# A change to a kernel

A Trainium2 kernel in raw Bass. Each change is traced through the code before it is run; then its result is given, and at the end why.

## The inputs

The reference program's inputs, by name, type and shape:

~~~text
L0_attn_x: float32 [4, 1024, 128]
L0_attn_wq: float32 [1, 128, 128]
L0_attn_wk: float32 [1, 128, 128]
L0_attn_wv: float32 [1, 128, 128]
L0_attn_wo: float32 [1, 128, 128]
L0_ffn_gate_weight: float32 [8, 128]
L0_ffn_W1: float32 [8, 128, 512]
L0_ffn_b1: float32 [8, 512]
L0_ffn_W2: float32 [8, 512, 128]
L0_ffn_b2: float32 [8, 128]
L0_ffn_Ws1: float32 [128, 512]
L0_ffn_bs1: float32 [512]
L0_ffn_Ws2: float32 [512, 128]
L0_ffn_bs2: float32 [128]
~~~

## The kernel

This version passes the check below. Parts that the changes do not touch are left out, as marked.

~~~python
from contextlib import ExitStack
import concourse.bass as bass
from concourse import mybir
ALU = mybir.AluOpType
ACT = mybir.ActivationFunctionType
AX = mybir.AxisListType
F32 = mybir.dt.float32
F32R = mybir.dt.float32r
BF16 = mybir.dt.bfloat16
I32 = mybir.dt.int32
P = 128
EPS = 1e-5
# ... lines 13 to 17 left out
RSQRT_MAGIC = 0x5F3759DF
def moe_layer(nc, x_in, wq_in, wk_in, wv_in, wo_in, gate_in, W1_in, b1_in, W2_in, b2_in,
              Ws1_in, bs1_in, Ws2_in, bs2_in, cos_in, sin_in, out):
    B, T, D = x_in.shape
    E, _, F = W1_in.shape
    assert D == P and F % P == 0 and T % 512 == 0
    TB = T // P
    NT = B * TB
    S = B * T
    NF = F // P
    K_TOP = 2 * S
    CH = 512
    NC = S // CH
    NE = E + 1
# ... lines 32 to 39 stand in the diff
    with ExitStack() as ctx:
        def sb(name, shape, dt):
            return ctx.enter_context(nc.sbuf_tensor(name, shape, dt))
        def pb(name, shape, dt):
            return ctx.enter_context(nc.psum_tensor(name, shape, dt))
        def sem(name):
            return ctx.enter_context(nc.semaphore(name))
        ident = sb("ident", [P, P], F32)
        ident_b = sb("ident_b", [P, P], BF16)
        mask_b = sb("mask_b", [P, P], BF16)
        before_b = sb("before_b", [P, P], BF16)
        ones_b = sb("ones_b", [P, P], BF16)
        pick_b = sb("pick_b", [P, E, P], BF16)
        costab = sb("costab", [P, T], F32)
        sintab = sb("sintab", [P, T], F32)
        w4 = sb("w4", [P, 4, D], F32)
        wvo = sb("wvo", [P, 3, D], F32)
        wp = sb("wp", [P, D], F32)
        rows = sb("rows", [NROWS, P], F32)
        cols = sb("cols", [P, NROWS], F32)
        gw_hi = sb("gw_hi", [P, P], F32R)
# ... lines 61 to 80 stand in the diff
        ra = sb("ra", [P, E, NT], F32)
        rb = sb("rb", [P, E, NT], F32)
        pow2 = sb("pow2", [P, E, NT], I32)
        rs = sb("rs", [P, 2, NT], F32)
        bit = sb("bit", [P, 32], I32)
        found = sb("found", [P, 1], I32)
        cand = sb("cand", [P, 1], I32)
        flag = sb("flag", [P, 1], I32)
        count_b = sb("count_b", [P, 1], BF16)
        count_f = sb("count_f", [P, 2], F32)
        eq_b = sb("eq_b", [P, E * NT], BF16)
        zeros = sb("zeros", [P, E * NT], F32)
        g_parts = sb("g_parts", [P, NT, 3, E], BF16)
        gT = sb("gT", [P, S], BF16)
        lgT = sb("lgT", [P, T], F32)
        w_raw = sb("w_raw", [P, 2, 2 * F], F32)
        w_hi = sb("w_hi", [P, 2, 2 * F], F32R)
        w_lo = sb("w_lo", [P, 2, 2 * F], F32R)
        h = [prob[:].rearrange("p a (f c) -> p (a f) c", c=CH), probT[:].rearrange("p a (f t) c -> p (a f) (t c)", f=2)]
        h_hi = sb("h_hi", [P, 2, NF, CH], F32R)
# ... lines 101 to 108 stand in the diff
        hbank = [big[f // 2][:, (f % 2) * 512:(f % 2) * 512 + 512] for f in range(NF)]
        s_w = sem("attention_weights_loaded")
        s_x = sem("x_loaded")
# ... lines 112 to 120 stand in the diff
        s_max = sem("row_max_ready")
        s_prob = sem("probs_ready")
        s_turn = sem("probs_turned")
        s_probT = sem("turned_probs_copied")
        s_att = sem("attention_tile_summed")
        s_x2 = sem("attention_added")
        s_hi2 = sem("normed2_hi_ready")
        s_lo2 = sem("normed2_lo_ready")
        s_lg = sem("logits_copied")
        s_lgT = sem("logits_turned")
        s_lgc = sem("logits_by_token_ready")
        s_gw = sem("gate_weight_ready")
        s_raw = sem("expert_weights_loaded")
        s_whi = sem("expert_weights_hi_ready")
# ... lines 135 to 141 left out
        s_gbank = sem("gate_rows_spread")
        s_gbc = sem("gate_rows_copied")
        s_gated = sem("expert_step_gated")
        s_acc = sem("expert_step_added")
        s_cnt = sem("count_ready")
        s_tot = sem("count_summed")
        s_gp = sem("gate_parts_ready")
        s_gt = sem("gate_parts_turned")
        s_gTc = sem("gate_parts_copied")
        s_fin = sem("result_turned")
        s_res = sem("result_added")
        s_out = sem("result_stored")
        s_dve = sem("vector_chain")
        s_pool0 = sem("pool_chain")
# ... lines 156 to 168 stand in the diff
            def w1_of(e):
                return W1_in[bass.ds(e, 1), :, :].rearrange("a d f -> d (a f)")
            def w2_of(e):
                return W2_in[bass.ds(e, 1), :, :].rearrange("a (c p) d -> p (a c) d", p=P)
            load_expert(0, Ws1_in, Ws2_in.rearrange("(c p) d -> p c d", p=P))
            sp.wait_ge(s_raw, 32)
            load_expert(1, w1_of(0), w2_of(0))
            with nc.sync.Fori(0, E // 2 - 1) as ep:
                for par in range(2):
                    sp.wait_ge(s_wlo, ep * 2 + (par + 2))
                    load_expert(par, w1_of(ep * 2 + (par + 1)), w2_of(ep * 2 + (par + 1)))
            sp.wait_ge(s_wlo, E)
            load_expert(0, w1_of(E - 1), w2_of(E - 1))
            for b in range(B):
                sp.wait_ge(s_res, b + 1)
                sp.dma_start(out[b, :, :].rearrange("(t p) d -> p t d", p=P),
                             x2[:, b * TB:(b + 1) * TB, :]).then_inc(s_out, 16)
            sp.wait_ge(s_out, 16 * B)
        @block.gpsimd
        def _(pool):
            g = nc.gpsimd
            n = [0]
            def then(ins):
                n[0] += 1
                ins.then_inc(s_pool0, 1)
                pool.wait_ge(s_pool0, n[0])
            then(g.memset(ident[:], 0.0))
            then(g.affine_select(out=ident[:], in_=ident[:], compare_op=ALU.not_equal, fill=1.0, base=0,
                                 pattern=[[-1, P]], channel_multiplier=1))
            g.tensor_copy(ident_b[:], ident[:]).then_inc(s_const, 1)
            then(g.memset(mask_b[:], 0.0))
            g.affine_select(out=mask_b[:], in_=mask_b[:], compare_op=ALU.is_ge, fill=MASKED, base=0,
                            pattern=[[-1, P]], channel_multiplier=1).then_inc(s_const, 1)
            g.memset(ones_b[:], 1.0).then_inc(s_const, 1)
            then(g.memset(before_b[:], 0.0))
            g.affine_select(out=before_b[:], in_=before_b[:], compare_op=ALU.is_ge, fill=1.0, base=0,
                            pattern=[[-1, P]], channel_multiplier=1).then_inc(s_const, 1)
            then(g.memset(pick_b[:], 0.0))
            for part in range(3):
                then(g.affine_select(out=pick_b[:], in_=pick_b[:], compare_op=ALU.not_equal, fill=1.0,
                                     base=-part * E, pattern=[[-1, E], [0, P]], channel_multiplier=1))
            g.memset(gw_hi[:].bitcast(F32), 0.0).then_inc(s_const, 1)
            g.memset(gw_lo[:].bitcast(F32), 0.0).then_inc(s_const, 1)
# ... lines 212 to 223 stand in the diff
                                ALU.subtract).then_inc(s_wlo, 1)
            def accumulate(done, c, par):
                pool.wait_ge(s_gated, done + 1)
                o = outT[:, bass.ds(c * CH, CH)]
                g.tensor_tensor(o, o, gated[:, par, :], ALU.add).then_inc(s_acc, 1)
            split_weights(0, 1)
            split_weights(1, 2)
            pool.wait_ge(s_acc, 2)
            with nc.gpsimd.Fori(0, NC // 2) as cp:
                for j in range(2):
                    accumulate(cp * 2 + j, cp * 2 + j, j)
            def expert(e, par, split):
                for j in range(2):
                    accumulate(e * NC + j, j, j)
                if split:
                    split_weights(1 - par, e + 2)
                with nc.gpsimd.Fori(1, NC // 2) as cp:
                    for j in range(2):
                        accumulate(e * NC + (cp * 2 + j), cp * 2 + j, j)
            with nc.gpsimd.Fori(0, E // 2 - 1) as ep:
                expert(ep * 2 + 1, 1, True)
                expert(ep * 2 + 2, 0, True)
            expert(E - 1, 1, True)
            expert(E, 0, False)
        @block.scalar
        def _(act):
            a = nc.scalar
            H = D // 2
            for j, w in ((0, wq_in), (2, wk_in)):
                w = w.rearrange("h m d -> m (h d)")
                act.dma_start(w4[:, j, :], w).then_inc(s_w, 16)
                act.dma_start(w4[:, j + 1, 0:H], w[:, H:D]).then_inc(s_w, 16)
                act.dma_start(w4[:, j + 1, H:D], w[:, 0:H]).then_inc(s_w, 16)
# ... lines 257 to 262 left out
            act.dma_start(rows[ROWS_GW:NROWS, :], gate_in).then_inc(s_w, 16)
            act.dma_start(costab[:], cos_in).then_inc(s_w, 16)
            act.dma_start(sintab[:], sin_in).then_inc(s_w, 16)
            act.wait_ge(s_w, 15 * 16)
            a.mul(w4[:, 0:2, :], w4[:, 0:2, :], QK_SCALE).then_inc(s_act0, 1)
            act.wait_ge(s_pe0, 1)
            a.copy(wvo[:, 1, :], turn[0][:, 0:P]).then_inc(s_act0, 1)
            act.wait_ge(s_pe0, 2)
            a.copy(cols[:], turn[1][:, 0:NROWS]).then_inc(s_act0, 1)
            act.wait_ge(s_act0, 3)
            act.wait_ge(s_const, 6)
            a.copy(gw_hi[:, 0:E], cols[:, ROWS_GW:NROWS]).then_inc(s_act0, 1)
            act.wait_ge(s_pe0, 3)
            a.copy(wp[:], turn[0][:, 0:P]).then_inc(s_act0, 1)
# ... lines 277 to 307 stand in the diff
                for f in range(NF):
                    act.wait_ge(s_h, s * NF + (f + 1))
                    if after:
                        act.wait_ge(s_hilo, s * 2 + (f // 2 - 3))
                    a.activation(h[par][:, f, :], hbank[f], ACT.Gelu_apprx_tanh,
                                 bias=bias[:, f:f + 1]).then_inc(s_gelu, 1)
                if gates:
                    act.wait_ge(s_gbank, s + (1 - NC))
                    act.wait_ge(s_gated, s - 1)
                    a.copy(gate_bc[:, par, :], summ[0][:]).then_inc(s_gbc, 1)
            position(0, 0, cols[:, 0:NF], False, after=False)
            position(1, 1, cols[:, 0:NF], False, after=False)
            with nc.scalar.Fori(1, NC // 2) as cp:
                for j in range(2):
                    position(cp * 2 + j, j, cols[:, 0:NF], False)
            def expert(e, par, split):
                bias = bias_now[:, par, :]
                a.copy(bias, cols[:, bass.ds(e * NF, NF)]).then_inc(s_bias, 1)
                act.wait_ge(s_bias, e)
                position(e * NC, 0, bias, True)
                position(e * NC + 1, 1, bias, True)
# ... lines 329 to 331 left out
                with nc.scalar.Fori(1, NC // 2) as cp:
                    for j in range(2):
                        position(e * NC + (cp * 2 + j), j, bias, True)
            with nc.scalar.Fori(0, E // 2 - 1) as ep:
                expert(ep * 2 + 1, 1, True)
                expert(ep * 2 + 2, 0, True)
            expert(E - 1, 1, True)
            expert(E, 0, False)
        @block.tensor
        def _(pe):
            t = nc.tensor
            pe.wait_ge(s_const, 9)
            pe.wait_ge(s_w, 15 * 16)
            t.transpose(turn[0][:, 0:P], wvo[:, 0, :], ident[:]).then_inc(s_pe0, 1)
            t.transpose(turn[1][:, 0:NROWS], rows[:], ident[0:NROWS, 0:NROWS]).then_inc(s_pe0, 1)
# ... lines 347 to 424 stand in the diff
                return m
            def hidden(c, s, w, f, first=False):
                if not first:
                    pe.wait_ge(s_gelu, s * NF + (f + 1 - NF))
                at = bass.ds(c * CH, CH)
                split_products(hbank[f], w, f * P, (xT_hi[:, at], xT_lo[:, at]), True, True).then_inc(s_h, 1)
            def output(s, w, par, f):
                if f % 2 == 0:
                    pe.wait_ge(s_hilo, s * 2 + (f // 2 + 1))
                m = split_products(turn[par][:], w, F + f * P, (h_hi[:, par, f, :], h_lo[:, par, f, :]),
                                   f == 0, f == NF - 1)
                if f == NF - 1:
                    m.then_inc(s_y, 1)
            pe.wait_ge(s_wlo, 1)
            for f in range(NF):
                hidden(0, 0, 0, f, first=True)
            def count(n):
                pe.wait_ge(s_cnt, n)
                t.matmul(summ[1][:, 0:1], ones_b[:], count_b[:], start=True, stop=True).then_inc(s_tot, 1)
            with nc.tensor.Fori(0, NBIT // 10) as r:
# ... lines 445 to 465 left out
            t.matmul(summ[0][:, 0:E * NT], before_b[:], eq_b[:], start=True, stop=True)
            t.matmul(summ[0][:, E * NT:2 * E * NT], ones_b[:], eq_b[:], start=True, stop=True).then_inc(s_tot, 1)
            pe.wait_ge(s_gp, 1)
            for n in range(4):
                if n >= 2:
                    pe.wait_ge(s_gTc, n - 1)
                for i in range(NT // 4):
                    m = t.transpose(summ[n % 2][0:3 * E, :].bitcast(BF16)[:, i * P:(i + 1) * P],
                                    g_parts[:, n * (NT // 4) + i, :, :].rearrange("p a e -> p (a e)"), ident_b[:])
                m.then_inc(s_gt, 1)
            def position(e, c, s, w, par, w_before):
# ... lines 477 to 479 left out
                t.matmul(summ[0][:], pick_b[:, bass.ds(e - 1, 1), :].rearrange("p a m -> p (a m)"),
                         gT[:, bass.ds(c * CH, CH)], start=True, stop=True).then_inc(s_gbank, 1)
                for f in range(NF):
                    output(s - 1, w_before, 1 - par, f)
            def expert(e, w):
# ... lines 485 to 487 left out
                with nc.tensor.Fori(1, NC // 2) as cp:
                    for j in range(2):
                        position(e, cp * 2 + j, e * NC + (cp * 2 + j), w, j, w)
            with nc.tensor.Fori(0, E // 2) as ep:
# ... lines 492 to 495 left out
            for b in range(B):
                if b == 0:
                    pe.wait_ge(s_gelu, NE * NC * NF)
                pe.wait_ge(s_acc, 2 + NC * E + 2 * (b + 1))
                if b >= 2:
                    pe.wait_ge(s_res, b - 1)
                for i in range(TB):
                    m = t.transpose(big[b % 2][:, i * P:(i + 1) * P],
                                    outT[:, (b * TB + i) * P:(b * TB + i + 1) * P], ident[:])
                m.then_inc(s_fin, 1)
        @block.vector
        def _(dve):
            vec = nc.vector
            class Chain:
                def __init__(self, base):
                    self.base, self.n = base, 0
                def then(self, ins):
                    self.n += 1
                    ins.then_inc(s_dve, 1)
                    dve.wait_ge(s_dve, self.base + self.n)
            start = Chain(0)
            for n in range(NBIT):
                m = vec.memset(bit[:, n:n + 1], 1 << (NBIT - 1 - n))
            start.then(m)
            start.then(vec.memset(found[:], 0))
            dve.wait_ge(s_act0, 4)
            vec.tensor_tensor(gw_lo[:, 0:E], cols[:, ROWS_GW:NROWS], gw_hi[:, 0:E].bitcast(F32),
# ... lines 523 to 592 stand in the diff
                vec.tensor_copy(h_hi[:, par, fs, :], h[par][:, fs, :]).then_inc(s_hp, 1)
            def lo_part(s, par, half):
                dve.wait_ge(s_hp, s * 2 + (half + 1))
                fs = slice(2 * half, 2 * half + 2)
                vec.tensor_tensor(h_lo[:, par, fs, :], h[par][:, fs, :], h_hi[:, par, fs, :].bitcast(F32),
                                  ALU.subtract).then_inc(s_hilo, 1)
            def gate(s, e, par, slot):
                dve.wait_ge(s_y, s + 1)
                dve.wait_ge(s_acc, s + 1)
                vec.scalar_tensor_tensor(gated[:, par, :], turn[par][:], cols[:, bass.ds(ROWS_B2 + e, 1)],
                                         gate_bc[:, slot, :], ALU.add, ALU.mult).then_inc(s_gated, 1)
            chain = Chain(base)
            hi_part(0, 0, 0)
# ... lines 606 to 608 left out
            dve.wait_ge(s_lgc, B)
            by_token = "p e t -> p t e"
            def spread(v_):
                return v_.unsqueeze(1).to_broadcast([P, E, NT])
            chain.then(vec.tensor_reduce(rs[:, 0, :], lg[:].rearrange(by_token), AX.X, ALU.max))
            chain.then(vec.tensor_tensor(ra[:], lg[:], spread(rs[:, 0, :]), ALU.subtract))
            chain.then(vec.tensor_scalar(ra[:], ra[:], -100.0, None, ALU.max))
            chain.then(vec.tensor_scalar(rb[:], ra[:], LOG2E, ROUND, ALU.mult, ALU.add))
            chain.then(vec.tensor_scalar(rb[:], rb[:], ROUND, -127.0, ALU.subtract, ALU.max))
            chain.then(vec.tensor_scalar(pow2[:], rb[:], 127.0, 8388608.0, ALU.add, ALU.mult))
            chain.then(vec.scalar_tensor_tensor(ra[:], rb[:], -LN2_HI, ra[:], ALU.mult, ALU.add))
            chain.then(vec.scalar_tensor_tensor(ra[:], rb[:], -LN2_LO, ra[:], ALU.mult, ALU.add))
            fact = [1.0, 1.0, 2.0, 6.0, 24.0, 120.0, 720.0, 5040.0]
            chain.then(vec.tensor_scalar(rb[:], ra[:], 1.0 / fact[7], None, ALU.mult))
            for d in range(6, 0, -1):
                chain.then(vec.scalar_tensor_tensor(rb[:], rb[:], 1.0 / fact[d], ra[:], ALU.add, ALU.mult))
            chain.then(vec.scalar_tensor_tensor(rb[:], rb[:], 1.0, pow2[:].bitcast(F32), ALU.add, ALU.mult))
            chain.then(vec.tensor_reduce(rs[:, 0, :], rb[:].rearrange(by_token), AX.X, ALU.add))
            chain.then(vec.reciprocal(rs[:, 1, :], rs[:, 0, :]))
            chain.then(vec.tensor_tensor(lg[:], rb[:], spread(rs[:, 1, :]), ALU.mult))
            flat = "p e t -> p (e t)"
            scores, ra_ = lg[:].rearrange(flat), ra[:].rearrange(flat)
            def bit_try(n, chain):
                b_n = bit[:, bass.ds(n, 1)]
                chain.then(vec.tensor_tensor(cand[:], found[:], b_n, ALU.bitwise_or))
                vec.tensor_scalar(ra_, scores, cand[:].bitcast(F32), None, ALU.is_ge, ALU.add,
                                  accum_out=count_b[:]).then_inc(s_cnt, 1)
            def bit_keep(n, chain):
                dve.wait_ge(s_tot, n + 1)
                chain.then(vec.tensor_scalar(flag[:], summ[1][:, 0:1], float(K_TOP), bit[:, bass.ds(n, 1)],
                                             ALU.is_ge, ALU.mult))
                chain.then(vec.tensor_tensor(found[:], found[:], flag[:], ALU.bitwise_or))
            base += chain.n
            with nc.vector.Fori(0, NBIT // 10) as r:
                chain = Chain(r * 30 + base)
                for j in range(2):
                    s, par = r * 2 + (1 + j), (1 + j) % 2
                    for n, work in enumerate((hi_part, lo_part, hi_part, lo_part, None)):
# ... lines 647 to 652 left out
                assert chain.n == 30
            chain = Chain(base + 3 * NBIT)
            limit = found[:].bitcast(F32)
            vec.tensor_scalar(ra_, scores, limit, None, ALU.is_gt, ALU.add, accum_out=count_b[:]).then_inc(s_cnt, 1)
            vec.tensor_scalar(eq_b[:], scores, limit, None, ALU.is_equal).then_inc(s_cnt, 1)
# ... lines 658 to 662 left out
            before, inside = summ[0][:, 0:E * NT], summ[0][:, E * NT:2 * E * NT]
            chain.then(vec.tensor_tensor_scan(ra_, inside, zeros[:], 0.0, ALU.add, ALU.add))
            chain.then(vec.tensor_tensor(ra_, ra_, inside, ALU.subtract))
            chain.then(vec.tensor_tensor(ra_, ra_, before, ALU.add))
            chain.then(vec.tensor_copy(count_f[:, 0:1], summ[1][:, 0:1]))
            chain.then(vec.tensor_scalar(ra_, ra_, count_f[:, 0:1], float(K_TOP), ALU.add, ALU.is_lt))
            chain.then(vec.tensor_tensor(ra_, ra_, eq_b[:], ALU.mult))
            chain.then(vec.scalar_tensor_tensor(ra_, scores, limit, ra_, ALU.is_gt, ALU.add))
            chain.then(vec.tensor_tensor(ra_, ra_, scores, ALU.mult))
            part = [g_parts[:, :, n, :].rearrange("p t e -> p e t") for n in range(3)]
            chain.then(vec.tensor_copy(part[0], ra[:]))
            chain.then(vec.tensor_tensor(rb[:], ra[:], part[0], ALU.subtract))
            chain.then(vec.tensor_copy(part[1], rb[:]))
            chain.then(vec.tensor_tensor(ra[:], rb[:], part[1], ALU.subtract))
            vec.tensor_copy(part[2], ra[:]).then_inc(s_gp, 1)
            for n in range(4):
                dve.wait_ge(s_gt, n + 1)
                m = vec.tensor_copy(gT[0:3 * E, n * (S // 4):(n + 1) * (S // 4)],
                                    summ[n % 2][0:3 * E, :].bitcast(BF16))
# ... lines 682 to 684 left out
            def position(e, s, par, first):
# ... lines 686 to 688 left out
                if not first:
# ... lines 690 to 694 left out
            def expert(e):
                position(e, e * NC, 0, True)
                position(e, e * NC + 1, 1, False)
                with nc.vector.Fori(1, NC // 2) as cp:
                    for j in range(2):
                        position(e, e * NC + (cp * 2 + j), j, False)
            with nc.vector.Fori(0, E // 2) as ep:
# ... lines 702 to 704 left out
            gate(NE * NC - 1, E, 1, 1)
            for b in range(B):
                dve.wait_ge(s_fin, b + 1)
                o = x2[:, b * TB:(b + 1) * TB, :].rearrange("p t d -> p (t d)")
                vec.tensor_tensor(o, o, big[b % 2][:], ALU.add).then_inc(s_res, 1)
def rotation_tables(T, D, base=10000.0):
    import numpy as np
    half = D // 2
    freqs = np.power(np.float32(base), -np.arange(half, dtype=np.float32) / np.float32(half)).astype(np.float32)
    angles = (freqs[:, None] * np.arange(T, dtype=np.float32)[None, :]).astype(np.float32)
# ... lines 715 to 718 left out
def kernel(**inputs):
# ... lines 720 to 724 left out
    B, T, D = arrays['L0_attn_x'].shape
    arrays['cos'], arrays['sin'] = rotation_tables(T, D)
    args = [nc.dram_tensor(name, a.shape, mybir.dt.from_np(a.dtype), kind="ExternalInput").ap()
            for name, a in arrays.items()]
    args.append(nc.dram_tensor("out", (B, T, D), F32, kind="ExternalOutput").ap())
# ... lines 730 to 732 left out
~~~

## The check

Each version is built for the chip and then run in the instruction-level simulator with its race detector on. The run must end, and the outputs must be finite and agree with the reference within bounds. A version can fail by a data race, a semaphore race, a deadlock, NaN or inf, wrong values, a read of memory that it has not written, or a refusal by the build. The simulator fills memory that was never written with NaN and refuses most reads of bytes that still belong to an earlier tile.

## Change 1, to the kernel above

~~~diff
--- before.py
+++ after.py
@@ -32,8 +32,7 @@
     QK_SCALE = 1.0 / D
     NBIT = 30
     assert NC == 8 and E % 2 == 0 and TB == 8 and NBIT == 5 * (NC - 2)
-    RING = TB + 8
-    R_XN, R_Q, R_QS, R_K, R_KS, R_V, R_S, R_XN2, R_LG = 0, 1, 2, 3, 4, 5, 6, 6 + TB, 7 + TB
+    ORDER = [TB - 1 - n // 2 if n % 2 == 0 else n // 2 for n in range(TB)]
     TURNS = sum((i + 4) // 4 for i in range(TB))
     ROWS_B1, ROWS_B2, ROWS_GW = 0, NE * NF, NE * NF + NE
     NROWS = ROWS_GW + E
@@ -61,20 +60,24 @@
         gw_lo = sb("gw_lo", [P, P], F32R)
         x2 = sb("x2", [P, NT, D], F32)
         xn = sb("xn", [P, TB, D], F32)
+        xn2 = sb("xn2", [P, TB, D], F32)
         xnT = sb("xnT", [P, T], F32)
         q = sb("q", [P, T], F32)
         k = sb("k", [P, T], F32)
-        qk_sin = sb("qk_sin", [P, T], F32)
         v = sb("v", [P, TB, D], F32)
         prob = sb("prob", [P, 2, T], F32)
         probT = sb("probT", [P, 2, TB, P], F32)
         neg_max = sb("neg_max", [P, TB], F32)
         row_sum = sb("row_sum", [P, TB], F32)
         row_inv = sb("row_inv", [P, TB], F32)
-        stats = sb("stats", [P, TB, 6], F32)
-        mv = sb("mv", [P, TB, 2], F32)
-        nw = sb("nw", [P, 4, TB], F32)
-        nwi = sb("nwi", [P, TB], I32)
+        stats = sb("stats", [P, NT, 6], F32)
+        mv = sb("mv", [P, NT, 2], F32)
+        stats2 = sb("stats2", [P, TB, 6], F32)
+        mv2 = sb("mv2", [P, TB, 2], F32)
+        inv1 = sb("inv1", [P, NT], F32)
+        inv2 = sb("inv2", [P, TB], F32)
+        nw = sb("nw", [P, 3, NT], F32)
+        nwi = sb("nwi", [P, NT], I32)
         xT_hi = sb("xT_hi", [P, S], F32R)
         xT_lo = sb("xT_lo", [P, S], F32R)
         lg = sb("lg", [P, E, NT], F32)
@@ -101,8 +104,10 @@
         h_lo = sb("h_lo", [P, 2, NF, CH], F32R)
         bias_now = sb("bias_now", [P, 2, NF], F32)
         gate_bc = sb("gate_bc", [P, 2, CH], F32)
+        nothing_v = sb("nothing_v", [P, 1], F32)
         gated = sb("gated", [P, 2, CH], F32)
         outT = sb("outT", [P, S], F32)
+        q_cos, q_sin, k_cos, k_sin = (outT[:, n * T:(n + 1) * T] for n in range(4))
         big = [pb(f"big{i}", [P, 1024], F32) for i in range(2)]
         turn = [pb(f"turn{i}", [P, 512], F32) for i in range(2)]
         summ = [pb(f"summ{i}", [P, 512], F32) for i in range(2)]
@@ -112,9 +117,16 @@
         s_const = sem("constants_ready")
         s_pe0 = sem("setup_products_done")
         s_act0 = sem("setup_copies_done")
-        s_xn = sem("normed_ready")
-        s_big = sem("scores_slot_filled")
-        s_xnT = sem("normed_turned")
+        s_xr = sem("x_of_later_batches_loaded")
+        s_xn = sem("normed1_ready")
+        s_xn2 = sem("normed2_ready")
+        s_xnp = sem("normed1_turned")
+        s_xnT = sem("normed1_turned_copied")
+        s_xn2p = sem("normed2_turned")
+        s_proj = sem("projection_summed")
+        s_vp = sem("values_summed")
+        s_lgp = sem("logits_summed")
+        s_s = sem("scores_summed")
         s_rot = sem("rotation_part_ready")
         s_qk = sem("query_or_key_ready")
         s_v = sem("values_ready")
@@ -156,13 +168,9 @@
         block = ctx.enter_context(nc.Block())
         @block.sync
         def _(sp):
-            def load_batch(b):
-                sp.dma_start(x2[:, bass.ds(b * TB, TB), :],
-                             x_in[bass.ds(b, 1), :, :].rearrange("a (t p) d -> p (a t) d", p=P)).then_inc(s_x, 16)
-            load_batch(0)
-            with nc.sync.Fori(1, B) as b:
-                sp.wait_ge(s_x, b * 16)
-                load_batch(b)
+            sp.dma_start(x2[:, 0:TB, :], x_in[0, :, :].rearrange("(t p) d -> p t d", p=P)).then_inc(s_x, 16)
+            sp.dma_start(x2[:, TB:NT, :],
+                         x_in[1:B, :, :].rearrange("b (t p) d -> p (b t) d", p=P)).then_inc(s_xr, 16)
             def load_expert(par, w1, w2):
                 sp.dma_start(w_raw[:, par, 0:F], w1).then_inc(s_raw, 16)
                 sp.dma_start(w_raw[:, par, F:2 * F].rearrange("p (c d) -> p c d", d=D), w2).then_inc(s_raw, 16)
@@ -212,12 +220,16 @@
             g.memset(gT[:].bitcast(F32), 0.0).then_inc(s_const, 1)
             g.memset(gate_bc[:, 1, :], 1.0).then_inc(s_const, 1)
             g.memset(zeros[:], 0.0).then_inc(s_const, 1)
+            def add_query(b):
+                pool.wait_ge(s_rot, b * 4 + 2)
+                g.tensor_tensor(q[:], q_cos, q_sin, ALU.add).then_inc(s_qk, 1)
+            add_query(0)
+            with nc.gpsimd.Fori(0, B - 1) as b:
+                pool.wait_ge(s_s, b * TB + TB)
+                add_query(b + 1)
+            pool.wait_ge(s_qk, 2 * B)
             for half in range(2):
                 g.memset(outT[:, half * (S // 2):(half + 1) * (S // 2)], 0.0).then_inc(s_acc, 1)
-            with nc.gpsimd.Fori(0, B) as b:
-                for j, t in enumerate((q, k)):
-                    pool.wait_ge(s_rot, b * 4 + (2 * j + 2))
-                    g.tensor_tensor(t[:], t[:], qk_sin[:], ALU.add).then_inc(s_qk, 1)
             def split_weights(par, n_whi):
                 pool.wait_ge(s_whi, n_whi)
                 g.tensor_tensor(w_lo[:, par, :], w_raw[:, par, :], w_hi[:, par, :].bitcast(F32),
@@ -277,31 +289,50 @@
             def split_weights(par, n_raw):
                 act.wait_ge(s_raw, n_raw)
                 a.copy(w_hi[:, par, :], w_raw[:, par, :]).then_inc(s_whi, 1)
-            with nc.scalar.Fori(0, B) as b:
-                act.wait_ge(s_big, b * RING + (R_XN + 1))
-                a.copy(xnT[:], big[R_XN % 2][:]).then_inc(s_xnT, 1)
-                act.wait_ge(s_big, b * RING + (R_V + 1))
-                a.copy(v[:].rearrange("p t d -> p (t d)"), big[R_V % 2][:]).then_inc(s_v, 1)
+            def turn_copy(b):
+                act.wait_ge(s_xnp, b + 1)
+                a.copy(xnT[:], big[1][:]).then_inc(s_xnT, 1)
+            def hi_copy(b):
+                act.wait_ge(s_xn2p, b + 1)
+                a.copy(xT_hi[:, bass.ds(b * T, T)], big[1][:]).then_inc(s_hi2, 1)
+            def logits_copy(b):
+                act.wait_ge(s_lgp, b + 1)
+                a.copy(lgT[:], big[1][:]).then_inc(s_lg, 1)
+            def exps(b, n):
+                i = ORDER[n]
+                act.wait_ge(s_max, b * TB + (n + 1))
+                a.activation(prob[:, n % 2, 0:(i + 1) * P], big[0][:, 0:(i + 1) * P], ACT.Exp,
+                             bias=neg_max[:, i:i + 1], accum_out=row_sum[:, i:i + 1]).then_inc(s_prob, 1)
+            def batch(b, post, prep):
+                exps(b, 0)
+                act.wait_ge(s_vp, b + 1)
+                a.copy(v[:].rearrange("p t d -> p (t d)"), big[1][:]).then_inc(s_v, 1)
                 used = 0
-                for i in range(TB + 1):
-                    if i < TB:
-                        n = (i + 1) * P
-                        act.wait_ge(s_max, b * TB + (i + 1))
-                        a.activation(prob[:, i % 2, 0:n], big[(R_S + i) % 2][:, 0:n], ACT.Exp,
-                                     bias=neg_max[:, i:i + 1],
-                                     accum_out=row_sum[:, i:i + 1]).then_inc(s_prob, 1)
-                    if i:
-                        j = i - 1
-                        if j >= 2:
-                            act.wait_ge(s_att, b * TB + (j - 1))
-                        for lo in range(0, j + 1, 4):
-                            m = min(4, j + 1 - lo)
-                            act.wait_ge(s_turn, b * TURNS + (used + 1))
-                            a.copy(probT[:, j % 2, lo:lo + m, :].rearrange("p t c -> p (t c)"),
-                                   turn[used % 2][:, 0:m * P]).then_inc(s_probT, 1)
-                            used += 1
-                act.wait_ge(s_big, b * RING + (R_XN2 + 1))
-                a.copy(xT_hi[:, bass.ds(b * T, T)], big[R_XN2 % 2][:]).then_inc(s_hi2, 1)
+                for n in range(TB):
+                    i = ORDER[n]
+                    if n >= 2:
+                        act.wait_ge(s_att, b * TB + (n - 1))
+                    for lo in range(0, i + 1, 4):
+                        m = min(4, i + 1 - lo)
+                        act.wait_ge(s_turn, b * TURNS + (used + 1))
+                        a.copy(probT[:, n % 2, lo:lo + m, :].rearrange("p t c -> p (t c)"),
+                               turn[used % 2][:, 0:m * P]).then_inc(s_probT, 1)
+                        used += 1
+                    if n + 1 < TB:
+                        exps(b, n + 1)
+                    if n == 0 and prep:
+                        turn_copy(b + 1)
+                    if n == 1 and post:
+                        hi_copy(b - 1)
+                    if n == 6 and post:
+                        logits_copy(b - 1)
+            turn_copy(0)
+            batch(0, False, True)
+            with nc.scalar.Fori(1, B - 1) as b:
+                batch(b, True, True)
+            batch(B - 1, True, False)
+            hi_copy(B - 1)
+            logits_copy(B - 1)
             split_weights(0, 32)
             split_weights(1, 64)
             def position(s, par, bias, gates, after=True):
@@ -347,78 +378,115 @@
             pe.wait_ge(s_act0, 2)
             t.matmul(turn[0][:, 0:P], wvo[:, 1, :], wvo[:, 2, :], start=True, stop=True).then_inc(s_pe0, 1)
             pe.wait_ge(s_act0, 5)
-            with nc.tensor.Fori(0, B) as b:
+            def turn_normed(b):
                 for i in range(TB):
-                    pe.wait_ge(s_xn, b * (2 * TB) + (i + 1))
-                    m = t.transpose(big[R_XN % 2][:, i * P:(i + 1) * P], xn[:, i, :], ident[:])
-                m.then_inc(s_big, 1)
-                pe.wait_ge(s_xnT, b + 1)
-                for use, w in ((R_Q, 0), (R_QS, 1), (R_K, 2), (R_KS, 3)):
-                    if use >= R_Q + 2:
-                        pe.wait_ge(s_rot, b * 4 + (use - R_Q - 1))
-                    for c in range(T // 512):
-                        m = t.matmul(big[use % 2][:, c * 512:(c + 1) * 512], w4[:, w, :],
-                                     xnT[:, c * 512:(c + 1) * 512], start=True, stop=True)
-                    m.then_inc(s_big, 1)
-                pe.wait_ge(s_rot, b * 4 + 3)
+                    pe.wait_ge(s_xn, b * TB + (i + 1))
+                    m = t.transpose(big[1][:, i * P:(i + 1) * P], xn[:, i, :], ident[:])
+                m.then_inc(s_xnp, 1)
+            def turn_normed2(b):
                 for i in range(TB):
-                    m = t.matmul(big[R_V % 2][:, i * P:(i + 1) * P], xnT[:, i * P:(i + 1) * P], wp[:],
+                    pe.wait_ge(s_xn2, b * TB + (i + 1))
+                    m = t.transpose(big[1][:, i * P:(i + 1) * P], xn2[:, i, :], ident[:])
+                m.then_inc(s_xn2p, 1)
+            def project(w, slot):
+                for c in range(T // 512):
+                    m = t.matmul(big[slot][:, c * 512:(c + 1) * 512], w4[:, w, :],
+                                 xnT[:, c * 512:(c + 1) * 512], start=True, stop=True)
+                m.then_inc(s_proj, 1)
+            def values():
+                for i in range(TB):
+                    m = t.matmul(big[1][:, i * P:(i + 1) * P], xnT[:, i * P:(i + 1) * P], wp[:],
                                  start=True, stop=True)
-                m.then_inc(s_big, 1)
-                def scores(i):
-                    if i == 0:
-                        pe.wait_ge(s_qk, b * 2 + 2)
-                    elif i == 1:
-                        pe.wait_ge(s_v, b + 1)
-                    else:
-                        pe.wait_ge(s_prob, b * TB + (i - 1))
-                    slot = big[(R_S + i) % 2]
-                    n = (i + 1) * P
-                    for c in range(0, n, 512):
-                        m = min(512, n - c)
-                        t.matmul(slot[:, c:c + m], q[:, i * P:(i + 1) * P], k[:, c:c + m],
-                                 start=True, stop=(c + m < n))
-                    t.matmul(slot[:, i * P:n], ident_b[:], mask_b[:], start=False, stop=True).then_inc(s_big, 1)
+                m.then_inc(s_vp, 1)
+            def logits(b):
+                for c in range(T // 512):
+                    at = bass.ds(b * T + c * 512, 512)
+                    for n, (gg, xx) in enumerate(((gw_hi, xT_hi), (gw_hi, xT_lo), (gw_lo, xT_hi))):
+                        m = t.matmul(big[1][:, c * 512:(c + 1) * 512], gg[:], xx[:, at],
+                                     start=(n == 0), stop=(n == 2))
+                m.then_inc(s_lgp, 1)
+            def turn_logits(b):
+                pe.wait_ge(s_lg, b + 1)
+                for i in range(TB):
+                    m = t.matmul(summ[0][:, 256 + i * E:256 + (i + 1) * E], lgT[:, i * P:(i + 1) * P],
+                                 ident[:, 0:E], start=True, stop=True)
+                m.then_inc(s_lgT, 1)
+            def scores(b, n):
+                i = ORDER[n]
+                for c in range(0, (i + 1) * P, 512):
+                    m = min(512, (i + 1) * P - c)
+                    t.matmul(big[0][:, c:c + m], q[:, i * P:(i + 1) * P], k[:, c:c + m],
+                             start=True, stop=(c + m < (i + 1) * P))
+                t.matmul(big[0][:, i * P:(i + 1) * P], ident_b[:], mask_b[:],
+                         start=False, stop=True).then_inc(s_s, 1)
+            def batch(b, post, prep):
+                pe.wait_ge(s_qk, b * 2 + 2)
+                scores(b, 0)
+                values()
                 used = 0
-                scores(0)
-                for i in range(TB):
-                    if i + 1 < TB:
-                        scores(i + 1)
-                    pe.wait_ge(s_prob, b * TB + (i + 1))
+                for n in range(TB):
+                    i = ORDER[n]
+                    pe.wait_ge(s_prob, b * TB + (n + 1))
                     first = used
                     for lo in range(0, i + 1, 4):
                         if used >= 2:
                             pe.wait_ge(s_probT, b * TURNS + (used - 1))
                         for j in range(lo, min(lo + 4, i + 1)):
                             m = t.transpose(turn[used % 2][:, (j - lo) * P:(j - lo + 1) * P],
-                                            prob[:, i % 2, j * P:(j + 1) * P], ident[:])
+                                            prob[:, n % 2, j * P:(j + 1) * P], ident[:])
                         m.then_inc(s_turn, 1)
                         used += 1
-                    if i >= 2:
-                        pe.wait_ge(s_x2, b * TB + (i - 1))
+                    if n + 1 < TB:
+                        scores(b, n + 1)
+                    if n == 0:
+                        pe.wait_ge(s_v, b + 1)
+                    if n >= 2:
+                        pe.wait_ge(s_x2, b * TB + (n - 1))
                     for j in range(i + 1):
                         if j % 4 == 0:
                             pe.wait_ge(s_probT, b * TURNS + (first + j // 4 + 1))
-                        m = t.matmul(summ[i % 2][:, 0:P], probT[:, i % 2, j, :], v[:, j, :],
+                        m = t.matmul(summ[n % 2][:, 0:P], probT[:, n % 2, j, :], v[:, j, :],
                                      start=(j == 0), stop=(j == i))
                     m.then_inc(s_att, 1)
-                for i in range(TB):
-                    pe.wait_ge(s_xn, b * (2 * TB) + (TB + i + 1))
-                    m = t.transpose(big[R_XN2 % 2][:, i * P:(i + 1) * P], xn[:, i, :], ident[:])
-                m.then_inc(s_big, 1)
-                pe.wait_ge(s_hi2, b + 1)
-                pe.wait_ge(s_lo2, b + 1)
-                for c in range(T // 512):
-                    at = bass.ds(b * T + c * 512, 512)
-                    for n, (gg, xx) in enumerate(((gw_hi, xT_hi), (gw_hi, xT_lo), (gw_lo, xT_hi))):
-                        m = t.matmul(big[R_LG % 2][:, c * 512:(c + 1) * 512], gg[:], xx[:, at],
-                                     start=(n == 0), stop=(n == 2))
-                m.then_inc(s_big, 1)
-                pe.wait_ge(s_lg, b + 1)
-                for i in range(TB):
-                    m = t.matmul(summ[0][:, i * E:(i + 1) * E], lgT[:, i * P:(i + 1) * P], ident[:, 0:E],
-                                 start=True, stop=True)
-                m.then_inc(s_lgT, 1)
+                    if n == 0 and prep:
+                        turn_normed(b + 1)
+                    if n == 1 and post:
+                        if prep:
+                            pe.wait_ge(s_xnT, b + 2)
+                        turn_normed2(b - 1)
+                    if 2 <= n < 6 and prep:
+                        if n == 2:
+                            pe.wait_ge(s_xnT, b + 2)
+                            if post:
+                                pe.wait_ge(s_lo2, b)
+                        else:
+                            pe.wait_ge(s_rot, b * 4 + (2 + n - 1))
+                        project(n - 2, 1)
+                    if n == 6 and post:
+                        pe.wait_ge(s_hi2, b)
+                        pe.wait_ge(s_lo2, b)
+                        if prep:
+                            pe.wait_ge(s_rot, b * 4 + 8)
+                        logits(b - 1)
+                if post:
+                    turn_logits(b - 1)
+            turn_normed(0)
+            pe.wait_ge(s_xnT, 1)
+            project(0, 0)
+            project(1, 1)
+            pe.wait_ge(s_rot, 1)
+            project(2, 0)
+            pe.wait_ge(s_rot, 2)
+            project(3, 1)
+            batch(0, False, True)
+            with nc.tensor.Fori(1, B - 1) as b:
+                batch(b, True, True)
+            batch(B - 1, True, False)
+            turn_normed2(B - 1)
+            pe.wait_ge(s_hi2, B)
+            pe.wait_ge(s_lo2, B)
+            logits(B - 1)
+            turn_logits(B - 1)
             def split_products(out_ap, w, at, xs, first, last):
                 for n, (ww, xx) in enumerate(((w_hi, xs[0]), (w_hi, xs[1]), (w_lo, xs[0]))):
                     m = t.matmul(out_ap, ww[:, w, at:at + P], xx, start=(first and n == 0), stop=(last and n == 2))
@@ -523,70 +591,119 @@
                               ALU.subtract).then_inc(s_gw, 1)
             def tile_of(b, i):
                 return x2[:, bass.ds(b * TB + i, 1), :].rearrange("p a d -> p (a d)")
-            def normalise(b, chain):
-                vec.memset(nw[:, 3, 0:1], 0.0)
-                for i in range(TB):
+            NEWTON = 3 + 3 * 3
+            def inverse_root(out, var, n, chain):
+                w, y, z = nw[:, 0, 0:n], nw[:, 1, 0:n], nw[:, 2, 0:n]
+                chain.then(vec.tensor_scalar(w, var, EPS, None, ALU.add))
+                chain.then(vec.tensor_scalar(nwi[:, 0:n], w.bitcast(I32), 1, None, ALU.logical_shift_right))
+                chain.then(vec.tensor_scalar(y.bitcast(I32), nwi[:, 0:n], -1.0, float(RSQRT_MAGIC), ALU.mult, ALU.add))
+                for r in range(3):
+                    chain.then(vec.tensor_tensor(z, y, w, ALU.mult))
+                    chain.then(vec.scalar_tensor_tensor(z, z, -0.5, y, ALU.mult, ALU.mult))
+                    if r < 2:
+                        chain.then(vec.scalar_tensor_tensor(y, z, 1.5, y, ALU.add, ALU.mult))
+                return vec.scalar_tensor_tensor(out, z, 1.5, y, ALU.add, ALU.mult)
+            def statistics(tiles, chain):
+                for i in tiles:
+                    m = vec.bn_stats(stats[:, i, :], x2[:, i, :])
+                chain.then(m)
+                for i in tiles:
                     m = vec.bn_aggr(mv[:, i, :], stats[:, i, :])
                 chain.then(m)
-                w, y, z = nw[:, 0, :], nw[:, 1, :], nw[:, 2, :]
-                chain.then(vec.tensor_scalar(w, mv[:, :, 1], EPS, None, ALU.add))
-                chain.then(vec.tensor_scalar(nwi[:], w.bitcast(I32), 1, None, ALU.logical_shift_right))
-                chain.then(vec.tensor_scalar(y.bitcast(I32), nwi[:], -1.0, float(RSQRT_MAGIC), ALU.mult, ALU.add))
-                for _ in range(3):
-                    chain.then(vec.tensor_tensor(z, y, w, ALU.mult))
-                    chain.then(vec.scalar_tensor_tensor(z, z, -0.5, y, ALU.mult, ALU.mult))
-                    chain.then(vec.scalar_tensor_tensor(y, z, 1.5, y, ALU.add, ALU.mult))
+            def rotate(j, slot, n):
+                dve.wait_ge(s_proj, n)
+                vec.tensor_tensor((q_cos, q_sin, k_cos, k_sin)[j], big[slot][:], (costab, sintab)[j % 2][:],
+                                  ALU.mult).then_inc(s_rot, 1)
+            def add_key(b):
+                dve.wait_ge(s_rot, b * 4 + 4)
+                vec.tensor_tensor(k[:], k_cos, k_sin, ALU.add).then_inc(s_qk, 1)
+            def row_max(b, n):
+                i = ORDER[n]
+                dve.wait_ge(s_s, b * TB + (n + 1))
+                vec.tensor_reduce(neg_max[:, i:i + 1], big[0][:, 0:(i + 1) * P], AX.X, ALU.max,
+                                  negate=True).then_inc(s_max, 1)
+            def statistics2(b, chain):
                 for i in range(TB):
-                    vec.tensor_scalar(xn[:, i, :], tile_of(b, i), mv[:, i, 0:1], nw[:, 1, i:i + 1],
-                                      ALU.subtract, ALU.mult).then_inc(s_xn, 1)
-            LINKS = 2 * (1 + 1 + 3 + 9) + TB
-            first = start.n
-            with nc.vector.Fori(0, B) as b:
-                chain = Chain(b * LINKS + first)
-                dve.wait_ge(s_x, b * 16 + 16)
+                    m = vec.bn_aggr(mv2[:, i, :], stats2[:, i, :])
+                chain.then(m)
+                chain.then(inverse_root(inv2[:], mv2[:, :, 1], TB, chain))
+            def scale1(b):
                 for i in range(TB):
-                    m = vec.bn_stats(stats[:, i, :], tile_of(b, i))
-                chain.then(m)
-                normalise(b, chain)
-                for use, dst, tab in ((R_Q, q, costab), (R_QS, qk_sin, sintab),
-                                      (R_K, k, costab), (R_KS, qk_sin, sintab)):
-                    dve.wait_ge(s_big, b * RING + (use + 1))
-                    if use == R_KS:
-                        dve.wait_ge(s_qk, b * 2 + 1)
-                    vec.tensor_tensor(dst[:], big[use % 2][:], tab[:], ALU.mult).then_inc(s_rot, 1)
-                def row_max(i):
-                    dve.wait_ge(s_big, b * RING + (R_S + i + 1))
-                    vec.tensor_reduce(neg_max[:, i:i + 1], big[(R_S + i) % 2][:, 0:(i + 1) * P], AX.X, ALU.max,
-                                      negate=True).then_inc(s_max, 1)
-                row_max(0)
+                    vec.tensor_scalar(xn[:, i, :], tile_of(b, i), mv[:, bass.ds(b * TB + i, 1), 0],
+                                      inv1[:, bass.ds(b * TB + i, 1)], ALU.subtract, ALU.mult).then_inc(s_xn, 1)
+            def scale2(b):
                 for i in range(TB):
-                    if i + 1 < TB:
-                        row_max(i + 1)
-                    if i:
-                        dve.wait_ge(s_x2, b * TB + i)
-                    dve.wait_ge(s_prob, b * TB + (i + 1))
-                    chain.then(vec.reciprocal(row_inv[:, i:i + 1], row_sum[:, i:i + 1]))
-                    dve.wait_ge(s_att, b * TB + (i + 1))
-                    vec.scalar_tensor_tensor(tile_of(b, i), summ[i % 2][:, 0:P], row_inv[:, i:i + 1],
-                                             tile_of(b, i), ALU.mult, ALU.add).then_inc(s_x2, 1)
-                    if i:
-                        vec.bn_stats(stats[:, i - 1, :], tile_of(b, i - 1))
-                dve.wait_ge(s_x2, b * TB + TB)
-                vec.memset(nw[:, 3, 0:1], 0.0)
-                chain.then(vec.bn_stats(stats[:, TB - 1, :], tile_of(b, TB - 1)))
-                normalise(b, chain)
-                assert chain.n == LINKS, chain.n
-                dve.wait_ge(s_big, b * RING + (R_XN2 + 1))
+                    vec.tensor_scalar(xn2[:, i, :], tile_of(b, i), mv2[:, i, 0:1], inv2[:, i:i + 1],
+                                      ALU.subtract, ALU.mult).then_inc(s_xn2, 1)
+            def low_part(b):
+                dve.wait_ge(s_xn2p, b + 1)
                 dve.wait_ge(s_hi2, b + 1)
                 at = bass.ds(b * T, T)
-                vec.tensor_tensor(xT_lo[:, at], big[R_XN2 % 2][:], xT_hi[:, at].bitcast(F32),
-                                  ALU.subtract).then_inc(s_lo2, 1)
-                dve.wait_ge(s_big, b * RING + (R_LG + 1))
-                vec.tensor_copy(lgT[:], big[R_LG % 2][:]).then_inc(s_lg, 1)
+                vec.tensor_tensor(xT_lo[:, at], big[1][:], xT_hi[:, at].bitcast(F32), ALU.subtract).then_inc(s_lo2, 1)
+            def logits_by_token(b):
                 dve.wait_ge(s_lgT, b + 1)
                 vec.tensor_copy(lg[:, :, bass.ds(b * TB, TB)],
-                                summ[0][:, 0:TB * E].rearrange("p (t e) -> p e t", e=E)).then_inc(s_lgc, 1)
-            base = first + B * LINKS
+                                summ[0][:, 256:256 + TB * E].rearrange("p (t e) -> p e t", e=E)).then_inc(s_lgc, 1)
+            def batch(b, post, prep, chain):
+                row_max(b, 0)
+                if prep:
+                    dve.wait_ge(s_xnp, b + 1)
+                    scale1(b + 1)
+                if post:
+                    statistics2(b - 1, chain)
+                for n in range(TB):
+                    i = ORDER[n]
+                    if n + 1 < TB:
+                        row_max(b, n + 1)
+                    if n == 0 and post:
+                        scale2(b - 1)
+                    if n == 2 and post:
+                        low_part(b - 1)
+                    if 3 <= n < 7 and prep:
+                        rotate(n - 3, 1, b * 4 + (4 + n - 2))
+                    if n == 7 and prep:
+                        dve.wait_ge(s_s, b * TB + TB)
+                        add_key(b + 1)
+                    if n:
+                        dve.wait_ge(s_x2, b * TB + n)
+                    dve.wait_ge(s_prob, b * TB + (n + 1))
+                    chain.then(vec.reciprocal(row_inv[:, i:i + 1], row_sum[:, i:i + 1]))
+                    dve.wait_ge(s_att, b * TB + (n + 1))
+                    vec.scalar_tensor_tensor(tile_of(b, i), summ[n % 2][:, 0:P], row_inv[:, i:i + 1],
+                                             tile_of(b, i), ALU.mult, ALU.add).then_inc(s_x2, 1)
+                    if n:
+                        vec.bn_stats(stats2[:, ORDER[n - 1], :], tile_of(b, ORDER[n - 1]))
+                dve.wait_ge(s_x2, b * TB + TB)
+                vec.memset(nothing_v[:], 0.0)
+                chain.then(vec.bn_stats(stats2[:, ORDER[TB - 1], :], tile_of(b, ORDER[TB - 1])))
+                vec.memset(nothing_v[:], 0.0)
+                if post:
+                    logits_by_token(b - 1)
+            dve.wait_ge(s_x, 16)
+            statistics(range(TB), start)
+            start.then(inverse_root(inv1[:, 0:TB], mv[:, 0:TB, 1], TB, start))
+            scale1(0)
+            dve.wait_ge(s_xr, 16)
+            statistics(range(TB, NT), start)
+            for j in range(4):
+                rotate(j, j % 2, j + 1)
+            add_key(0)
+            m = inverse_root(inv1[:, TB:NT], mv[:, TB:NT, 1], NT - TB, start)
+            start.then(m)
+            batch(0, False, True, start)
+            LINKS = 1 + NEWTON + TB + 1
+            first = start.n
+            with nc.vector.Fori(1, B - 1) as b:
+                chain = Chain((b - 1) * LINKS + first)
+                batch(b, True, True, chain)
+                assert chain.n == LINKS, chain.n
+            chain = Chain(first + LINKS * (B - 2))
+            batch(B - 1, True, False, chain)
+            statistics2(B - 1, chain)
+            scale2(B - 1)
+            low_part(B - 1)
+            logits_by_token(B - 1)
+            base = chain.base + chain.n
             def hi_part(s, par, half):
                 dve.wait_ge(s_gelu, s * NF + (2 * half + 2))
                 fs = slice(2 * half, 2 * half + 2)
~~~

### Trace

1. The diff in its order.
 - Constants: `RING` and the `R_*` uses go. `ORDER` comes, with values 7,0,6,1,5,2,4,3.
 - SBUF: `xn2`, per-batch `stats`/`mv` of NT rows, `stats2`, `mv2`, `inv1`, `inv2`, `nothing_v` come and `qk_sin` goes. `q_cos..k_sin` alias `outT`.
 - Semaphores: `s_big` is replaced by one semaphore per product.
 - sync: two x loads, on `s_x` and `s_xr`.
 - gpsimd: `add_query` runs before the `outT` memsets.
 - scalar: turn, hi, logits, exp and value copies are interleaved over batches.
 - tensor: `big[0]` serves scores only. `big[1]` serves everything else of batches b-1, b and b+1. Logits turns go to `summ[0]` from column 256.
 - vector: statistics up front, rotations of b+1 and norm 2 of b-1 inside batch b.

2. Shapes. `assert NC == 8` with CH=512 gives S=4096, and TB=8 gives T=1024, so B=4 and NT=32. The four aliases end at 4T=4096, which is exactly `outT`. `TURNS` is 12 in any order of i. SBUF growth is about 1.5 KiB, since `xn2` offsets `qk_sin`. Net new semaphores are eight.

3. Chain counts. `inverse_root` chains 3 links, then 3+3+2, and the caller chains the returned one: 12 = `NEWTON`. A middle batch has 1+12 from `statistics2`, 8 reciprocals and 1 final `bn_stats`: 22 = `LINKS`. The assert holds.

4. Is `s_qk` ambiguous now that two engines raise it? The wait `b*2+2` needs both halves of batch b. The query of b+1 needs `s_s >= b*TB+8` and the key of b+1 needs the same, and those scores follow the wait on PE. No foreign increment can fill it. The `outT` memsets wait for `s_qk >= 8`, after all eight adds. The first `q_cos` rewrite, at vector n=3, follows a `row_max` whose scores needed `s_qk`. The alias closes.

5. `big[0]`: `scores(b, n+1)` follows `pe.wait_ge(s_prob, b*TB+(n+1))`, and that exp followed the row max. `scores(0,0)` follows `s_qk >= 2`, hence rotations 0 to 3. This closes.

6. `prob` and `probT`: `exps(b,n+1)` comes after the scalar engine has waited for the turns of n, so slot n-1 is free. The `probT` copy of n waits `s_att >= b*TB+n-1`, the sum of n-2. For n=0,1 of the next batch, the first exp depends on scores issued after the last sums, and the Trainium skill's TensorE page says matmuls complete in program order. This closes.

7. `big[1]`, first half of a batch.
 - `values` follows `s_qk`, or for post batches also `s_lg` from `turn_logits`.
 - `turn_normed(b+1)` follows `s_v`.
 - `turn_normed2(b-1)` follows `s_xnT >= b+2`, or `s_v` in the last batch.
 - The first `project` waits `s_xnT` and, with post, `s_lo2 >= b`; the low part itself followed `s_hi2`.
 All closed.

8. `big[1]`, the four projections. Does each wait for the rotation that reads the previous one?
 - `s_rot` is 4 after the setup rotations. In batch 0 vector n=3 makes it 5, n=4 makes it 6, n=5 makes it 7, n=6 makes it 8.
 - PE n=2 issues `project(0, 1)`. PE n=3 does `pe.wait_ge(s_rot, b * 4 + (2 + n - 1))`, which for b=0 is 4, then `project(1, 1)` into the same two banks. Its reader is the rotation that brings the count to 5. The value 4 was met before the batch began.
 - n=4 waits for 5 where the reader of project 1 gives 6. n=5 waits for 6 where 7 is needed. For b=1 the n=3 wait is 8, where 9 is needed. The wait is one short every time. The setup sequence can lag by two because it alternates `big[0]` and `big[1]`; here there is one slot.

9. Does another wait order them? PE in n=3 waits for `s_prob` 4, `s_x2` 2 and the `s_probT` copies of tile n=3. The vector engine reaches `rotate(0, 1, 5)` only after `row_max(0, 4)`, which needs `scores(0, 4)`, issued by PE in that same n=3. Between those scores and `project(1, 1)` PE has only i=1, two 128-column products. The vector engine has a 768-column reduction and then a 1024-column multiply. None of PE's waits depends on that multiply. So PE writes `big[1]` while VectorE has yet to read it or is reading it. The PSUM page of the Trainium skill makes a simultaneous write and read of one bank and quadrant a collision. If the write wins entirely, the rotation takes the wrong projection.

10. `summ[0]` at the end of a post batch. `turn_logits` writes columns 256 up after n=7. The last `s_x2` wait, at n=7, is `b*TB+6`, covering sums 0 to 5. Sum 6 lies in `summ[0][:, 0:P]`, and the vector engine reads it for its seventh increment. `s_lg >= b` comes from a scalar copy independent of it. The columns are disjoint but the bank is the same, so this is a second possible bank conflict, met later, in batch 1.

11. Deadlock? PE n=6 `logits` waits `s_rot >= 4b+8`. The vector engine gives it at n=6 after `row_max(b,7)`, whose scores PE issued earlier in n=6. `low_part` needs `s_hi2`, given after `exps(b,2)`, whose scores and maximum come before. `scale1(b+1)` needs `s_xnp >= b+1`, already given. No cycle appears.

12. Weighing: sums, aliases, chain counts and deadlock checks close. The short wait of step 8 is met first, in batch 0 at n=3, is not covered by any other wait, and overlaps on the likely timing. The forecast is a data race on `big[1]` between the next projection and the rotation; the bank sharing of step 10 is a lesser fault of the same kind. Wrong values would only be the consequence.

Verdict before the run: it fails with a data race (chance of passing: 4 in 100).

### Result

The version failed with a data race.

~~~text
PsumBankConflict: PSUM bank conflict (core 0): DVE READ(big1) and the earlier PE WRITE(big1) both use PSUM bank 2, partitions 0-31, and nothing orders them: the earlier instruction is PE instruction #87 and engine DVE is only synchronized with PE instructions through #84.
Prior Instruction I-1438 :  PE Matmult wait:S[rotation_part_ready]>=4 out=[dt.float32@big1_set:[[1024, 128], [1, 512]]] in=[dt.float32@xnT_set:[[1024, 128], [1, 512]], dt.float32@w4_set+128:[[512, 128], [1, 128]]] start_tensor_calc=True stop_tensor_calc=True tile_size=(128, 128) tile_position=(0, 0) 
Current Instruction I-3056 : DVE TensorTensor wait:S[projection_summed]>=5 out=[dt.float32@outT_set:[[4096, 128], [1, 1024]]] in=[dt.float32@big1_set:[[1024, 128], [1, 1024]], dt.float32@costab_set:[[1024, 128], [1, 1024]]] op=AluOpType.mult  update:S[rotation_part_ready]++1
~~~

## Trying a fix

Step 8: PE's wait `S[rotation_part_ready]>=4` guards the write to `big1`, while the DVE multiply behind `projection_summed` 5 raises it to 5. The repair needs `b * 4 + (2 + n)`. Step 10's `summ[0]` slip needs `s_x2` at `b * TB + 7` before `turn_logits`.

~~~diff
--- before.py
+++ after.py
@@ -461,5 +461,5 @@
                                 pe.wait_ge(s_lo2, b)
                         else:
-                            pe.wait_ge(s_rot, b * 4 + (2 + n - 1))
+                            pe.wait_ge(s_rot, b * 4 + (2 + n))
                         project(n - 2, 1)
                     if n == 6 and post:
@@ -470,4 +470,5 @@
                         logits(b - 1)
                 if post:
+                    pe.wait_ge(s_x2, b * TB + (TB - 1))
                     turn_logits(b - 1)
             turn_normed(0)
~~~

At n=3, 4 and 5 the waits become 5, 6 and 7, so each projection follows its predecessor's reader. The vector engine gives each after a row maximum whose scores PE issued earlier in that n, so no cycle arises. The added `s_x2` wait needs only sum 6, already issued. No semaphore count or space changes. A hidden race or a wrong value remains the main risk. Chance of passing: 83 in 100.

The patched version passed the check.

The run confirms that both waits together leave no conflict that the check finds; the patched version was not run on a chip. The patch cures the fault of step 8 and closes the gap of step 10. It gives up the overlap of a projection with the rotation that reads the previous one, and that of `turn_logits` with the read of sum 6. The `s_x2` wait was not tested alone, so its need rests on the code.

## Why change 1 failed

Two engines' accesses to one PSUM bank and quadrant must be ordered, by the Trainium skill's PSUM page. Before the change `big` alternated, so a wait that lagged by two projections named the slot's last reader. The logits turns followed the second norm, hence every `s_x2` increment of their batch. On a chip the result could be wrong: the page reports an error and wrong data when they meet, and a write that comes first replaces the projection (not run).

The trace in hindsight. The forecast was right. Steps 8 and 9 decided it, and they hold. The message prints the wait for 4; the 5 it prints is of `projection_summed`, and the 5 needed of `s_rot` follows from the code.

Step 1 is false in "`big[0]` serves scores only": the setup calls `project(0, 0)` and `project(2, 0)`, as step 8 itself notes. It holds only inside the batches.

Step 2 is false in "Net new semaphores are eight": the diff adds ten `sem` lines and removes three, so seven net.

Step 7 is false in "for post batches also `s_lg` from `turn_logits`": batch 1 has `post` but batch 0 calls no `turn_logits`. There `s_qk >= 4` protects `values`.

Step 10 named a second fault in `summ[0]`. No run shows it.

To carry over. When products that alternated between two PSUM slots are moved into one, check that each write is ordered, by its own wait or by another, after the reader of the immediately preceding product. Where the wait counts that reader's increments, work out the value from the semaphore's real starting count.
